# A change to a kernel

A Trainium2 kernel in raw Bass. Each change is traced through the code before it is run; then its result is given, and at the end why.

## The inputs

The reference program's inputs, by name, type and shape:

~~~text
x: float32 [12500, 32]
src: int32 [200000]
dst: int32 [200000]
edge_attr3_2x32: float32 [200000, 2, 32]
L0_gnn_W_l_in: float32 [64, 32]
L0_gnn_b_l_in: float32 [64]
L0_gnn_W_r_in: float32 [64, 32]
L0_gnn_W_l_out: float32 [32, 64]
L0_gnn_b_l_out: float32 [32]
L0_gnn_W_r_out: float32 [32, 64]
L1_gnn_W1: float32 [32, 32]
L1_gnn_b1: float32 [32]
L1_gnn_W2s: float32 [32, 64]
L1_gnn_b2s: float32 [64]
L1_gnn_W2d: float32 [32, 64]
L1_gnn_b2d: float32 [64]
L1_gnn_attn: float32 [1, 2, 32]
~~~

## The kernel

This version passes the check below. Parts that the changes do not touch are left out, as marked.

~~~python
import concourse.bass as bass
from concourse import mybir
from concourse.alu_op_type import AluOpType as ALU
from contextlib import ExitStack
F32 = mybir.dt.float32
I32 = mybir.dt.int32
BF16 = mybir.dt.bfloat16
F16 = mybir.dt.float16
ACT = mybir.ActivationFunctionType
AX = mybir.AxisListType
DVE_ENGINE = [mybir.EngineType.DVE]
SP_ENGINE = [mybir.EngineType.SP]
P = 128
# ... lines 14 to 17 left out
SLOTS = 4
SG = 2
ST = SG * K
IG = SLOTS * SG
F = 32
HID = 64
H = 2
ROW = HID + H
PART = 7
BEFORE = 3
SROWS = 64
BIG = 1.0e38
EPS = 1e-5
# ... lines 31 to 41 stand in the diff
        tile = 0
        for span, tiles, per_block, per_bank in CLASSES:
            for _ in range(tiles // per_block):
                block, first = len(self.blocks), len(self.units)
                banks, step = [], 2 if span == per_bank else 1
                for t in range(tile, tile + per_block, step):
                    item = len(self.items)
                    self.items.append({"tiles": list(range(t, t + step)), "span": span, "first": None})
# ... lines 50 to 52 left out
                for u in range(len(banks) // 2):
                    pair = banks[2 * u:2 * u + 2]
                    for item, _, _ in pair:
                        if self.items[item]["first"] is None:
                            self.items[item]["first"] = len(self.units)
                        self.items[item]["last"] = len(self.units)
                    self.units.append({"banks": pair, "block": block, "column": 2 * u * per_bank,
                                       "per_bank": per_bank})
# ... lines 61 to 83 stand in the diff
                n += 1
        assert n == count
        return at
# ... lines 87 to 89 left out
    rows = groups // K
# ... lines 91 to 96 left out
class Link:
    def __init__(self, engine, sem):
        self.engine, self.sem, self.count, self.base = engine, sem, 0, 0
    def __call__(self, instruction):
        instruction.then_inc(self.sem, 1)
        self.count += 1
        self.engine.wait_ge(self.sem, self.base + self.count)
    def iteration(self, i, per_iteration, before):
        self.base, self.count = i * per_iteration + before, 0
    def after(self, total):
# ... lines 107 to 109 left out
def build(nc, x, src, dst, edge_attr, wl_in, bl_in, wr_in, wl_out, bl_out, wr_out,
          w1, b1, w2s, b2s, w2d, b2d, attn, out):
    N, E = x.shape[0], src.shape[0]
    IT, G, J, NCH = sizes(N, E)
    LONG = K * GROUP
    NK = NCH * K
    FULLJ, RESTJ = E // LONG, E % LONG
    assert J <= P and RESTJ % K == 0 and N % K == 0
    y_dram = nc.dram_tensor("y_scratch", (NCH * GROUP, F), F32, kind="Internal").ap()
# ... lines 119 to 126 left out
    def skewed(engine, chunks, lags, step, unroll=2, peel=0):
# ... lines 128 to 137 left out
    with ExitStack() as whole:
        def sb(name, shape, dt=F32, ctx=whole):
            return ctx.enter_context(nc.sbuf_tensor(name, shape, dt))
        by_slot = {stage: [whole.enter_context(nc.semaphore(f"{stage}_gathered{s}")) for s in range(SLOTS)]
                   for stage in ("sum_x", "sum_y", "scores")}
        alone = {stage: whole.enter_context(nc.semaphore(f"{stage}_gathered"))
                 for stage in ("all_x", "all_y", "scores", "messages")}
        spent = []
        def new_sem(ctx, name):
            sem = ctx.enter_context(nc.semaphore(name))
            spent.append(sem.num)
            return sem
# ... lines 150 to 152 left out
                def _(dve):
                    dve.sem_clear(range(min(spent), max(spent) + 1))
            spent.clear()
        ident = sb("ident", [P, P])
# ... lines 157 to 161 left out
        w_out_t = sb("w_out_t", [HID, HID])
# ... lines 163 to 165 left out
        scratch = sb("scratch", [P, 16400])
# ... lines 167 to 172 left out
        head = Head()
        HB, T1 = len(head.blocks), HEAD_TILES
        JH = -(-T1 // 16)
# ... lines 176 to 181 stand in the diff
        head_key, at = scratch[:, at:at + HT], at + HT
        head_low, at = scratch[:, at:at + HT], at + HT
        count_up, at = scratch[:, at:at + WIDEST * NK // 2].bitcast(F16), at + WIDEST * NK // 2
        sums, at = scratch[:, at:at + 2 * F].rearrange("p (w f) -> p w f", w=2), at + 2 * F
        places, at = scratch[:, at:at + 2 * WINDOW].rearrange("p (w q) -> p w q", w=2), at + 2 * WINDOW
        lows, at = scratch[:, at:at + RING * P].bitcast(BF16).rearrange("p (i w q) -> p i w q", i=RING, w=2), at + RING * P
        assert at <= 16400
        flat_rest = rest[:, :, :, :].rearrange("p c k f -> p (c k) f")
# ... lines 190 to 194 left out
        flat_nodes = nodes[:, :, :, :].rearrange("p c k f -> p (c k) f")
        with ExitStack() as ctx:
# ... lines 197 to 206 left out
            w_rows = sb("w_rows", [HID, 4, HID], F32, ctx)
# ... lines 208 to 214 left out
            lowest = sb("lowest", [P, 1], F32, ctx)
            bad = sb("bad", [P, 5], F32, ctx)
            steps = scratch[:, 3 * LONG:4 * LONG]
# ... lines 218 to 224 stand in the diff
            start_row, limit_row = spare[0:1, 0:HT], spare[0:1, HT:2 * HT]
            of_class = lambda at: spare[0:1, at:at + len(CLASSES) * P].rearrange("a (c q) -> a c q", q=P)
            within_f = of_class(2 * HT)
            within_i, spread_i = (scratch[0:rows, at:at + len(CLASSES) * P].bitcast(I32)
# ... lines 229 to 258 left out
            turned = new_sem(ctx, "turned")
            turned_used = new_sem(ctx, "turned_used")
            w_turned = new_sem(ctx, "w_turned")
# ... lines 262 to 268 left out
            def _(pool):
# ... lines 270 to 277 left out
                pool.iota(count_i, [[1, WIDEST * NK]], base=0, channel_multiplier=0).then_inc(within_made, 1)
# ... lines 279 to 281 left out
                for i, (span, _, per_block, _) in enumerate(CLASSES):
                    pool.iota(spread_i[:, i, 0:per_block * span].rearrange("p (t d) -> p t d", d=span),
                              [[1, per_block], [0, span]], base=0, channel_multiplier=-1).then_inc(within_made, 1)
# ... lines 285 to 321 left out
            def _(act):
# ... lines 323 to 340 left out
                for span, tiles, per_block, _ in CLASSES:
                    blocks = tiles // per_block
# ... lines 343 to 349 left out
            def _(dve):
                link = Link(dve, link_sem)
                last = min(96, FULLJ // 32 * 32)
# ... lines 353 to 366 left out
                dve.wait_ge(turned, 1)
# ... lines 368 to 370 left out
                dve.wait_ge(turned, 2)
# ... lines 372 to 394 left out
                for span, tiles, per_block, _ in CLASSES:
                    blocks = tiles // per_block
# ... lines 397 to 414 left out
                dve.wait_ge(within_made, 3 + 2 * len(CLASSES))
                dve.tensor_copy(count_up, count_i)
                dve.tensor_scalar(spread_f, spread_i, 0, None, ALU.is_equal)
                dve.wait_ge(columns_loaded, len(CLASSES) * 16)
# ... lines 419 to 421 left out
                link(dve.tensor_copy(within[:, :], ps_w[:, 0, 0:len(CLASSES)]))
                link(dve.tensor_copy(head_rel[:, :], ps_w[:, 1, 0:HB]))
                b = 0
# ... lines 425 to 431 stand in the diff
                dve.memset(mark[:, :], 1.0).then_inc(head_placed, 1)
                dve.wait_ge(win_spread, 1)
# ... lines 434 to 470 left out
                for first in (0, ROW):
                    link(dve.tensor_tensor(linear[:, :], w_node[:, first:first + HID], attn_whole[0:F + 1, :], ALU.mult))
                    link(dve.tensor_scalar(linear[:, :], linear[:, :], SLOPE, None, ALU.mult))
                    link(dve.tensor_reduce(w_node[:, first + HID:first + ROW],
                                           linear[:, :].rearrange("p (h f) -> p h f", h=H), AX.X, ALU.add))
# ... lines 476 to 483 stand in the diff
                for which in range(2):
                    if which:
# ... lines 486 to 490 left out
                    t.then_inc(turned, 1)
# ... lines 492 to 506 left out
                pe.matmul(ps_s[:, 1, 0:T1 - 512], ones[0:1, :], limit_row[0:1, 512:T1], start=True, stop=True)\
                  .then_inc(limits_spread, 1)
                pe.wait_ge(within_ready, 1)
                for i in range(len(CLASSES)):
# ... lines 511 to 517 stand in the diff
                pe.matmul(ps_w[:, 1, 0:HB], ones[0:1, :], head_win_f[0:1, :], start=True, stop=True)\
                  .then_inc(head_spread, 1)
                pe.wait_ge(head_placed, 1)
# ... lines 521 to 536 stand in the diff
                cells = ring[:, 0:RING * WIDEST * NK].rearrange("p (i q) -> p i q", i=RING)
                ps_c = [ctx.enter_context(nc.psum_tensor(f"{tag}_ps_c{i}", [P, 2, 512], F32)) for i in range(2)]
                ps_d = ctx.enter_context(nc.psum_tensor(f"{tag}_ps_d", [P, 512], F32))
                ps_w = ctx.enter_context(nc.psum_tensor(f"{tag}_ps_w", [2 * F, 512], F32))
# ... lines 541 to 550 stand in the diff
                    for i in range(slots):
                        s = i % SLOTS
                        if i >= SLOTS:
                            pool.wait_ge(summed, i - SLOTS + 1)
                        pool.sem_inc(opened, 1)
                        for t in range(ST):
                            g, k = (n0 + i) * SG + t // K, t % K
                            pool.indirect_dma_start(
# ... lines 559 to 569 stand in the diff
                            part = u // 4
                            act.activation(parts[:, :, part * F:(part + 1) * F], carry, ACT.Copy).then_inc(cut, 1)
                        c, odd = divmod(u - TURN, 2)
                        if values is not None and 0 <= c < NCH and not odd:
                            act.wait_ge(turned, c + 1)
                            act.activation(table_a[F:2 * F, c * GROUP:(c + 1) * GROUP]
                                           .rearrange("f (p k) -> f k p", k=K),
                                           ps_w[F:2 * F, :].rearrange("f (k p) -> f k p", k=K), ACT.Copy)\
# ... lines 578 to 583 stand in the diff
                        act.activation(
                            counts[:, b % 2, :, unit["column"]:unit["column"] + 2 * q]
                            .rearrange("p a (h d) -> p h a d", h=2),
                            ps_c[u % 2][:, :, 0:q * NK].rearrange("p h (d a) -> p h a d", a=NK),
# ... lines 588 to 602 stand in the diff
                        if values is not None and 0 <= c < NCH and not odd:
                            if c:
                                pe.wait_ge(placed, c)
                            for k in range(K):
# ... lines 607 to 625 stand in the diff
                                pe.wait_ge(head_added, b)
                            pe.matmul(ps_w[0:F, 0:WINDOW], sums[0:columns, b % 2, :], places[0:columns, b % 2, :],
                                      start=True, stop=True).then_inc(windowed, 1)
                        for i in taken.get(step, ()):
                            pe.wait_ge(onehot_ready, i + 1)
                            if i >= 2:
                                pe.wait_ge(tail_added, (i - 1) * SG)
# ... lines 633 to 637 left out
                            m.then_inc(summed, 1)
                @block.vector
                def _(dve):
                    def make_onehot(i):
                        if i >= 2:
                            dve.wait_ge(summed, i - 1)
                        dve.tensor_tensor(
                            onehot[:, i % 2, :, :], wide(iota[:, :], 1, [P, ST, WINDOW]),
                            wide(dst_rel[:, (n0 + i) * SG:(n0 + i + 1) * SG, :].rearrange("p g k -> p (g k)"), 2,
# ... lines 647 to 654 stand in the diff
                                              head_key[:, tile:tile + 1], None, ALU.is_equal)
# ... lines 656 to 668 stand in the diff
                            dve.wait_ge(cut, step // 4 + 1)
# ... lines 670 to 685 stand in the diff
                            dve.wait_ge(windowed, b + 1)
                            if tail:
                                dve.wait_ge(tail_added, tail)
                            if b:
                                dve.wait_ge(head_added, b)
                            to = table_a[0:F, bass.ds(first, WINDOW)]
                            dve.tensor_tensor(to, to, ps_w[0:F, 0:WINDOW], ALU.add).then_inc(head_added, 1)
                            added = b + 1
                        for i in taken.get(step, ()):
                            if i + 1 < slots:
                                make_onehot(i + 1)
                            if i % SLOTS == 0:
                                last = min(G, (n0 + i + SLOTS) * SG)
# ... lines 699 to 701 left out
                            dve.wait_ge(summed, i + 1)
                            for g in range(SG):
                                if tail:
                                    dve.wait_ge(tail_added, tail)
                                if added:
                                    dve.wait_ge(head_added, added)
                                to = table_a[0:F, bass.ds(starts[i % SLOTS * SG + g], WINDOW)]
                                dve.tensor_tensor(to, to, ps_g[i % 2][:, g, :], ALU.add).then_inc(tail_added, 1)
# ... lines 710 to 717 left out
        def done(engine, instruction, sem, count):
            instruction.then_inc(sem, 1)
            engine.wait_ge(sem, count)
        def general_sum(tag, rows, table, slots, fill):
            with ExitStack() as ctx:
                rel = sb(f"{tag}_rel", [P, ST], F32, ctx)
                ps = ctx.enter_context(nc.psum_tensor(f"{tag}_ps", [rows, WINDOW], F32))
                sem = lambda n: new_sem(ctx, f"{tag}_{n}")
                zeroed, begun, dst_in, asked, onehot_ready, summed, added, stepped = map(sem, (
# ... lines 727 to 736 left out
                def _(sp):
                    def body(n, left):
                        sp.wait_ge(asked, n + 1)
                        sp.dma_start(rel[:, :], dcol_dram[:, bass.ds(n * ST, ST)]).then_inc(dst_in, 16)
                        programs["sync"](sp, n, left)
                    over(sp, body)
                @block.gpsimd
                def _(pool):
                    def body(n, left):
                        programs["gpsimd"](pool, n)
                    over(pool, body)
                @block.scalar
                def _(act):
                    def body(n, left):
                        programs["scalar"](act, n)
                    if "scalar" in programs:
                        over(act, body)
                @block.tensor
                def _(pe):
                    def body(n, left):
                        pe.wait_ge(programs["filled"], (n + 1) * programs["signals"])
                        pe.sem_inc(begun, 1)
                        with pe.Fori(0, NB) as b:
                            pe.wait_ge(onehot_ready, n * NB + b + 1)
                            for t in range(ST):
                                m = pe.matmul(ps[:, :], gath[:, 0, t, 0:rows], onehot[:, 0, t, :],
                                              start=(t == 0), stop=(t == ST - 1))
                            m.then_inc(summed, 1)
                    over(pe, body)
# ... lines 766 to 812 left out
                def _(sp):
                    with only_if_general(sp):
                        with sp.Fori(0, NS) as n:
                            sp.wait_ge(asked, n + 1)
                            sp.dma_start(near[:, :], dcol_dram[:, bass.ds(n * ST, ST)]).then_inc(dst_in, 16)
                        sp.wait_ge(scored, 1)
                        sp.dma_start(e_dram.rearrange("(g p k) h -> p g (k h)", p=P, k=K),
                                     general_e.rearrange("p g k h -> p g (k h)")).then_inc(stored, 16)
                        sp.wait_ge(stored, 16)
                @block.gpsimd
                def _(pool):
                    with only_if_general(pool):
                        with pool.Fori(0, NS) as n:
                            pool.wait_ge(indices, n + 1)
                            pool.sem_inc(opened, 1)
                            for end, table in enumerate((fs_dram, fd_dram)):
                                for t in range(ST):
                                    pool.indirect_dma_start(
                                        out=gath[:, end, t, 0:table.shape[1]], out_offset=None, in_=table,
                                        in_offset=bass.IndirectOffsetOnAxis(ap=idx_buf[:, end, t:t + 1], axis=0),
                                    ).then_inc(gathered, 16)
# ... lines 834 to 855 left out
        def general_softmax():
            with ExitStack() as ctx:
# ... lines 858 to 872 left out
                def _(sp):
                    with only_if_general(sp):
                        for s in passes:
                            with sp.Fori(0, J) as q:
                                sp.wait_ge(s["asked"], q + 1)
                                sp.dma_start(scratch[:, 0:H * LONG],
                                             e_dram.rearrange("(j q) h -> j (q h)", q=LONG)[bass.ds(q, 1), :]
                                             .to_broadcast([P, H * LONG])).then_inc(s["rows_in"], 16)
                                sp.dma_start(dst_all, drow_dram[bass.ds(q, 1), :].to_broadcast([P, LONG]))\
                                  .then_inc(s["rows_in"], 16)
                        sp.wait_ge(stats_ready, 1)
                        sp.dma_start(nd_dram.rearrange("(b p) c -> p b c", p=P), stats[:, :, :]).then_inc(stored, 16)
                        sp.wait_ge(stored, 16)
                @block.scalar
                def _(act):
                    with only_if_general(act):
                        s = passes[1]
                        with act.Fori(0, J) as q:
                            with act.Fori(0, NB) as b:
                                act.wait_ge(s["centred"], q * NB + b + 1)
                                act.activation(val, val, ACT.Exp).then_inc(s["exp"], 1)
                @block.gpsimd
                def _(pool):
                    with only_if_general(pool):
                        pool.iota(idx_buf[:, 0, 0:1], [[0, 1]], base=0, channel_multiplier=1).then_inc(number_in, 1)
                @block.vector
                def _(dve):
                    link = Link(dve, link_sem)
                    with only_if_general(dve):
# ... lines 902 to 905 left out
                        for which, s in enumerate(passes):
                            with dve.Fori(0, J) as q:
# ... lines 908 to 911 left out
                                with dve.Fori(0, NB) as b:
# ... lines 913 to 918 left out
                                    sums = stats[:, bass.ds(b, 1), H:2 * H].rearrange("p b h -> p (b h)")
# ... lines 920 to 923 left out
                                    op, kept = (ALU.add, sums) if which else (ALU.max, tops)
                                    done(dve, dve.tensor_reduce(found[:, :], val, AX.X, op), s["found"], step)
                                    done(dve, dve.tensor_tensor(kept, kept, found[:, :], op), s["kept"], step)
                                    done(dve, dve.tensor_scalar(number[:, :], number[:, :], float(P), None, ALU.add),
                                         s["stepped"], step)
                        sums = stats[:, :, H:2 * H]
# ... lines 930 to 932 left out
        def messages():
            gathered = alone["messages"]
            def fill(ctx, asked):
                near = sb("general_near", [P, ST], F32, ctx)
                exps = sb("general_exps", [P, ST, H], F32, ctx)
                weight = sb("general_weight", [P, ST, H], F32, ctx)
                sem = lambda n: new_sem(ctx, f"gm_{n}")
                near_in, indices, opened, filled, r_in, link_sem, less, exp_done, centred, msg_exp = map(sem, (
# ... lines 941 to 945 left out
                def on_sync(sp, n, left):
                    sp.dma_start(near[:, :], dcol_dram[:, bass.ds(n * ST, ST)]).then_inc(near_in, 16)
                    for g in range(SG):
                        parts = min(P, max(0, left - g * GROUP) // K)
# ... lines 950 to 969 left out
                def on_vector(dve, n):
# ... lines 971 to 990 left out
                    dve.tensor_tensor(heads(en), heads(en), over(weight[:, :, :]), ALU.mult).then_inc(centred, 1)
                    dve.wait_ge(msg_exp, n + 1)
                    link(dve.tensor_reduce(weight[:, :, :], heads(en), AX.X, ALU.add))
                    link(dve.reciprocal(weight[:, :, :], weight[:, :, :]))
                    dve.tensor_tensor(heads(en), heads(en), over(weight[:, :, :]), ALU.mult).then_inc(filled, 1)
                return {"vector": on_vector, "gpsimd": on_gpsimd, "sync": on_sync, "scalar": on_scalar,
                        "filled": filled, "signals": 1}
# ... lines 998 to 1004 stand in the diff
            y_sb, left = (scratch[:, i * NK * F:(i + 1) * NK * F].rearrange("p (a f) -> p a f", f=F) for i in range(2))
            hid = scratch[0:HID, at:at + 2 * GROUP].rearrange("p (w k q) -> p w k q", w=2, k=K)
            ps_h = [ctx.enter_context(nc.psum_tensor(f"ps_h{i}", [HID, K, P], F32)) for i in range(2)]
            ps_y = [ctx.enter_context(nc.psum_tensor(f"ps_y{i}", [P, K, HID], F32)) for i in range(2)]
            sem = lambda n: new_sem(ctx, f"n0_{n}")
            h_summed, h_ready, y_summed, y_used, y_stored, cut, less = map(
                sem, ("h_summed", "h_ready", "y_summed", "y_used", "y_stored", "cut", "less"))
# ... lines 1012 to 1054 left out
            def _(dve):
                def take_off(g, part):
                    rows = spans[g]
                    dve.wait_ge(cut, g * 3 + part + 1)
                    dve.tensor_tensor(left[:, rows, :], (left if part else y_sb)[:, rows, :],
                                      parts[:, rows, part * F:(part + 1) * F], ALU.subtract).then_inc(less, 1)
# ... lines 1061 to 1071 left out
            def _(pool):
                for c in range(NCH):
                    pool.wait_ge(h_summed, c + 1)
                    pool.memset(table_a[0:F, c * GROUP:(c + 1) * GROUP], 0.0)
            @block.sync
            def _(sp):
                for g in range(len(spans)):
                    sp.wait_ge(y_used, (g + 1) * SPAN)
                    sp.dma_start(y_dram[g * SPAN * GROUP:(g + 1) * SPAN * GROUP, :]
# ... lines 1081 to 1087 stand in the diff
        def layer_norm(dve, act_sqrt, sqrt_done, link, v, work, mean, var, result):
            link(dve.tensor_reduce(mean[:, :], v, AX.X, ALU.add))
# ... lines 1090 to 1097 left out
        with ExitStack() as ctx:
# ... lines 1099 to 1105 left out
            sem = lambda n: new_sem(ctx, f"n1_{n}")
            (staged, bias_loaded, turned, link_sem, var_ready, sqrt_done, x1_ready, x_turned, x_copied, f_summed,
             f_copied, r_copied) = map(sem, (
                "staged", "bias_loaded", "turned", "link", "var_ready", "sqrt_done", "x1_ready", "x_turned",
                "x_copied", "f_summed", "f_copied", "r_copied"))
            stored = [sem(f"stored{i}") for i in range(2)]
            flat_rest = rest[:, :, :, :].rearrange("p c k f -> p (c k) f")
            with ExitStack() as part:
# ... lines 1114 to 1116 left out
                def _(sp):
                    sp.dma_start(bl_out_b[:, :], bl_out.rearrange("(a f) -> a f", a=1).to_broadcast([P, F]))\
                      .then_inc(bias_loaded, 16)
                    sp.wait_ge(bias_loaded, 16)
                @block.tensor
                def _(pe):
                    for c in range(NCH):
                        for k in range(K):
                            t = pe.transpose(ps[:, c * K + k, :], table_a[0:F, c * GROUP + k:(c + 1) * GROUP:K],
                                             ident[0:F, 0:F])
                    t.then_inc(turned, 1)
                @block.scalar
                def _(act):
                    act.wait_ge(var_ready, 1)
                    act.activation(var[:, :], var[:, :], ACT.Sqrt).then_inc(sqrt_done, 1)
                @block.vector
                def _(dve):
                    link = Link(dve, link_sem)
                    link(dve.tensor_tensor(flat_nodes, flat_nodes, flat_rest, ALU.add))
                    dve.wait_ge(bias_loaded, 16)
                    link(dve.tensor_tensor(flat_nodes, flat_nodes, wide(bl_out_b[:, :], 1, [P, NK, F]), ALU.add))
                    dve.wait_ge(turned, 1)
                    link(dve.tensor_tensor(flat_nodes, flat_nodes, ps[:, :, :], ALU.add))
                    layer_norm(dve, var_ready, sqrt_done, link, flat_nodes, work, mean, var, flat_nodes)
                    dve.memset(xt[F:F + 1, :, :, :], 1.0)
# ... lines 1142 to 1197 left out
            def _(pool):
                pool.memset(table_a[0:HID, :], 0.0)
                pool.memset(e_tab[:, :, :, :], 0.0)
            @block.sync
            def _(sp):
                def step(c, par, lo, hi):
                    if inside(NCH, lo, hi, 0):
                        sp.wait_ge(f_copied, c + 1)
                        for which, table in enumerate((fs_dram, fd_dram)):
                            sp.dma_start(table[bass.ds(c * GROUP, GROUP), :].rearrange("(p k) f -> p (k f)", k=K),
                                         fsd[:, par, which, :, :].rearrange("p k f -> p (k f)")).then_inc(stored[par], 16)
                skewed(sp, NCH, 0, step)
                sp.wait_ge(stored[0], (NCH + 1) // 2 * 32)
                sp.wait_ge(stored[1], NCH // 2 * 32)
# ... lines 1212 to 1243 left out
            weight = sb("weight", [P, SLOTS, ST * H], F32, ctx)
            bias = sb("bias", [P, SLOTS, ST * H], F32, ctx)
            total = sb("total", [P, SLOTS, ST * H], F32, ctx)
            ends = sb("ends", [P, 4], F32, ctx)
# ... lines 1248 to 1256 left out
            def sem(n):
                return new_sem(ctx, f"e_{n}")
# ... lines 1259 to 1261 left out
            onehot_ready, opened = sem("onehot_ready"), sem("opened")
# ... lines 1263 to 1271 left out
             added) = map(sem, ("multiplied", "top_ready", "bias_ready", "exp_done", "sum_ready", "rec_ready",
                                "msg_ready", "oh_msg_ready", "summed", "added"))
# ... lines 1274 to 1729 left out
        with ExitStack() as ctx:
# ... lines 1731 to 1742 left out
            def _(pe):
                for g, rows in enumerate(spans):
                    if g >= 4:
                        pe.wait_ge(taken_in, g - 3)
                    for i, a in enumerate(range(rows.start, rows.stop)):
                        c, k = divmod(a, K)
                        to = ps[g % 4 * 2 + i // 16][:, i % 16 * F:(i % 16 + 1) * F]
                        m = pe.matmul(to, table_a[0:HID, c * GROUP + k:(c + 1) * GROUP:K], w1_twice[:, :], start=True,
                                      stop=True)
                    m.then_inc(projected, 1)
            @block.scalar
            def _(act):
                for g, rows in enumerate(spans):
                    act.wait_ge(var_ready, g + 1)
                    act.activation(var[:, rows], var[:, rows], ACT.Sqrt).then_inc(sqrt_done, 1)
            @block.vector
            def _(dve):
                link = Link(dve, link_sem)
                def centre(g, rows):
                    v, m = flat_rest[:, rows, :], mean[:, rows]
                    dve.wait_ge(projected, g + 1)
                    for half, lo, hi in ((0, 0, 16), (1, 16, SPAN * K)):
                        part = flat_rest[:, rows.start + lo:rows.start + hi, :]
                        added = dve.tensor_tensor(part, part, ps[g % 4 * 2 + half][:, 0:(hi - lo) * F]
# ... lines 1767 to 1786 left out
            def _(sp):
                full, sent = N // GROUP, 0
                for g in range(len(spans)):
                    lo, hi = g * SPAN, min((g + 1) * SPAN, full)
                    sp.wait_ge(out_ready, g + 1)
                    sp.dma_start(out[lo * GROUP:hi * GROUP, :].rearrange("(c p k) f -> p c (k f)", p=P, k=K),
                                 nodes[:, lo:hi, :, :].rearrange("p c k f -> p c (k f)")).then_inc(stored, 16)
                    sent += 16
                left = (N - full * GROUP) // K
                sp.dma_start(out[full * GROUP:N, :].rearrange("(p k) f -> p (k f)", k=K),
                             nodes[0:left, full, :, :].rearrange("p k f -> p (k f)")).then_inc(stored, 16)
                sp.wait_ge(stored, sent + 16)
# ... lines 1799 to 1801 left out
def kernel(**inputs):
# ... lines 1803 to 1807 left out
    for name in _INS:
        a = np.ascontiguousarray(inputs[name])
        arrays[f"in_{name}"] = a
        args.append(nc.dram_tensor(f"in_{name}", a.shape, mybir.dt.from_np(a.dtype), kind="ExternalInput").ap())
# ... lines 1812 to 1814 left out
~~~

## The check

Each version is built for the chip and then run in the instruction-level simulator with its race detector on. The run must end, and the outputs must be finite and agree with the reference within bounds. A version can fail by a data race, a semaphore race, a deadlock, NaN or inf, wrong values, a read of memory that it has not written, or a refusal by the build. The simulator fills memory that was never written with NaN and refuses most reads of bytes that still belong to an earlier tile.

## Change 1, to the kernel above

~~~diff
--- before.py
+++ after.py
@@ -31,11 +31,13 @@
 SLOPE = 0.2
 CLAMPED = "set-up clamps the starts"
 NOWHERE = 1 << 20
-CLASSES = ((4, 224, 32, 4), (8, 288, 16, 4), (12, 280, 10, 4), (16, 56, 8, 4))
+CLASSES = ((4, 224, 32, 4), (8, 288, 16, 4), (12, 280, 10, 4), (16, 184, 8, 4))
+FIRST_TILES = 848
 HEAD_TILES = sum(tiles for _, tiles, _, _ in CLASSES)
 WIDEST = max(span for span, _, _, _ in CLASSES)
 RING = 4
 LEAD = 2
+QUARTERS = 4
 class Head:
     def __init__(self):
         self.blocks, self.units, self.items = [], [], []
@@ -61,23 +63,40 @@
                 self.blocks.append({"tile": tile, "tiles": per_block, "span": span, "columns": per_block * span,
                                     "first": first, "end": len(self.units)})
                 tile += per_block
-        self.steps = len(self.units) + 8
-        self.products, self.parts_at, self.window_at, self.add_at = {}, {}, {}, {}
-        for b, block in enumerate(self.blocks):
-            after = block["end"]
-            if b + 1 < len(self.blocks):
-                length = self.blocks[b + 1]["end"] - after - 2
+        self.first_blocks = sum(block["tile"] < FIRST_TILES for block in self.blocks)
+class Plan:
+    def __init__(self, head, read, blocks):
+        self.read, self.blocks = read, head.blocks[:blocks]
+        self.first_unit = head.blocks[read]["first"]
+        self.first_item = head.units[self.first_unit]["banks"][0][0]
+        self.end_unit = head.blocks[blocks - 1]["end"]
+        self.end_item = head.units[self.end_unit - 1]["banks"][1][0] + 1
+        self.products, self.parts_at, self.window_at, self.add_at, self.unit_at = {}, {}, {}, {}, {}
+        self.weight = [2350.0] * (QUARTERS * read)
+        for b in range(read):
+            for i in range(QUARTERS):
+                self.products.setdefault(b * QUARTERS + i, []).append((b, i, QUARTERS))
+            self.ends(b, (b + 1) * QUARTERS)
+        for u in range(self.first_unit, self.end_unit):
+            self.unit_at[len(self.weight)] = u
+            self.weight.append(900.0)
+        for b in range(read, blocks):
+            after = QUARTERS * read + head.blocks[b]["end"] - self.first_unit
+            if b + 1 < blocks:
+                length = head.blocks[b + 1]["end"] - head.blocks[b]["end"] - 2
             else:
                 length = 4
             for i in range(length):
                 self.products.setdefault(after + i, []).append((b, i, length))
-            self.parts_at.setdefault(after + length + 1, []).append(b)
-            self.window_at.setdefault(after + length + 2, []).append(b)
-            self.add_at.setdefault(after + length + 3, []).append(b)
+            self.ends(b, after + length + 1)
+        self.steps = len(self.weight) + 8
+    def ends(self, b, after):
+        self.parts_at.setdefault(after, []).append(b)
+        self.window_at.setdefault(after + 1, []).append(b)
+        self.add_at.setdefault(after + 2, []).append(b)
     def slots(self, count):
-        weight = [2 * unit["per_bank"] for unit in self.units]
-        whole, at, n, done = sum(weight), {}, 0, 0
-        for u, w in enumerate(weight):
+        whole, at, n, done = sum(self.weight), {}, 0, 0
+        for u, w in enumerate(self.weight):
             done += w
             while n < count and done * (count + 1.5) >= whole * (n + 1.5):
                 at.setdefault(u, []).append(n)
@@ -176,6 +195,7 @@
         assert T1 % ST == 0 and NK * 5 <= 512
         HT = JH * 16
         COUNTS = NK * P
+        count_dram = nc.dram_tensor("count_scratch", (head.first_blocks, P, NK * P), BF16, kind="Internal").ap()
         head_win = sb("head_win", [1, HB], I32)
         head_rel = sb("head_rel", [P, HB])
         at = COUNTS
@@ -218,7 +238,7 @@
             reach = scratch[:, 4 * LONG:4 * LONG + G * K]
             bad_row = sb("bad_row", [1, P], F32, ctx)
             ps_t = ctx.enter_context(nc.psum_tensor("ps_t", [P, 16, P], F32))
-            ps_w = ctx.enter_context(nc.psum_tensor("ps_w", [P, 8, 64], F32))
+            ps_w = ctx.enter_context(nc.psum_tensor("ps_w", [P, 4, 128], F32))
             ps_b = ctx.enter_context(nc.psum_tensor("ps_b", [P, 512], F32))
             ps_s = ctx.enter_context(nc.psum_tensor("ps_starts", [P, 2, 512], F32))
             spare = e_tab[:, :, :, :].rearrange("p g k h -> p (g k h)")[:, len(CLASSES) * P:]
@@ -425,7 +445,7 @@
                 for i, (span, tiles, per_block, _) in enumerate(CLASSES):
                     blocks = tiles // per_block
                     columns = head_rel[0:per_block * span, b:b + blocks]
-                    dve.scalar_tensor_tensor(columns, ps_w[0:per_block * span, 6, b:b + blocks],
+                    dve.scalar_tensor_tensor(columns, ps_w[0:per_block * span, 3, b:b + blocks],
                                              within[0:per_block * span, i:i + 1],
                                              columns, ALU.add, ALU.subtract)
                     b += blocks
@@ -476,8 +496,8 @@
                 dve.wait_ge(w_turned, 1)
                 dve.tensor_copy(w_in_t[0:F, :], ps_w[0:F, 2, 0:HID])
                 dve.tensor_copy(w_in_t[F:2 * F, :], ps_w[F:2 * F, 2, 0:HID])
-                dve.tensor_copy(w_out_t[:, 0:F], ps_w[0:HID, 4, 0:F])
-                dve.tensor_copy(w_out_t[:, F:HID], ps_w[0:HID, 5, 0:F])
+                dve.tensor_copy(w_out_t[:, 0:F], ps_w[0:HID, 2, HID:HID + F])
+                dve.tensor_copy(w_out_t[:, F:HID], ps_w[0:HID, 2, HID + F:2 * HID])
             @block.tensor
             def _(pe):
                 pe.wait_ge(rows_ready, 1)
@@ -511,7 +531,7 @@
                     pe.transpose(ps_w[:, 0, i:i + 1], within_f[0:1, i, :], ident[0:1, 0:1])
                 b = 0
                 for i, (span, tiles, per_block, _) in enumerate(CLASSES):
-                    pe.matmul(ps_w[0:per_block * span, 6, b:b + tiles // per_block],
+                    pe.matmul(ps_w[0:per_block * span, 3, b:b + tiles // per_block],
                               spread_f[0:per_block, i, 0:per_block * span],
                               column_f[0:per_block, b:b + tiles // per_block], start=True, stop=True)
                     b += tiles // per_block
@@ -521,16 +541,20 @@
                 pe.wait_ge(w_loaded, 15 * 16)
                 pe.transpose(ps_w[0:F, 2, 0:HID], w_rows[0:HID, 0, 0:F], ident[0:HID, 0:HID])
                 pe.matmul(ps_w[F:2 * F, 2, 0:HID], w_rows[0:HID, 1, 0:F], ident[0:HID, 0:HID], start=True, stop=True)
-                pe.transpose(ps_w[0:HID, 4, 0:F], w_rows[0:F, 2, :], ident[0:F, 0:F])
-                pe.transpose(ps_w[0:HID, 5, 0:F], w_rows[0:F, 3, :], ident[0:F, 0:F]).then_inc(w_turned, 1)
+                pe.transpose(ps_w[0:HID, 2, HID:HID + F], w_rows[0:F, 2, :], ident[0:F, 0:F])
+                pe.transpose(ps_w[0:HID, 2, HID + F:2 * HID], w_rows[0:F, 3, :], ident[0:F, 0:F]).then_inc(w_turned, 1)
                 pe.wait_ge(win_ready, 1)
                 pe.matmul(ps_b[:, 0:G], ones[0:1, :], win_f[0:1, :], start=True, stop=True).then_inc(win_spread, 1)
                 pe.wait_ge(bad_ready, 1)
                 pe.transpose(ps_b[0:1, 0:P], bad[:, 3:4], ident[:, :]).then_inc(bad_turned, 1)
         TURN = 150
-        def segment_sum_pass(tag, table_dram, values, carry):
-            n0, slots = T1 // ST, IT * SLOTS - T1 // ST
-            taken = head.slots(slots)
+        def segment_sum_pass(tag, table_dram, values, carry, plan, store):
+            done = plan.blocks[-1]["tile"] + plan.blocks[-1]["tiles"]
+            n0, slots = done // ST, IT * SLOTS - done // ST
+            taken = plan.slots(slots)
+            read = plan.read
+            def kept_before(b):
+                return head.blocks[b]["end"] - plan.first_unit
             with ExitStack() as ctx:
                 counts = scratch[:, 0:COUNTS].bitcast(BF16).rearrange("p (w a q) -> p w a q", w=2, a=NK)
                 ring = e_tab[:, :, :, :].rearrange("p g k h -> p (g k h)").bitcast(BF16)
@@ -541,10 +565,15 @@
                 ps_g = [ctx.enter_context(nc.psum_tensor(f"{tag}_ps_g{i}", [F, K, WINDOW], F32)) for i in range(2)]
                 sem = lambda n: new_sem(ctx, f"{tag}_{n}")
                 gathered = by_slot[tag]
+                def product_of(b):
+                    return ps_c[1][:, 1, 0:3 * F] if b < read and b % 2 else ps_d[:, 0:3 * F]
                 opened, padded, cells_made, counted, kept, cut, less, multiplied, summed_up, windowed, \
-                    head_added, onehot_ready, summed, tail_added, turned, placed = map(sem, (
+                    head_added, onehot_ready, summed, tail_added, turned, placed, quarter_used = map(sem, (
                         "opened", "padded", "cells_made", "counted", "kept", "cut", "less", "multiplied",
-                        "summed_up", "windowed", "head_added", "onehot_ready", "summed", "tail_added", "turned", "placed"))
+                        "summed_up", "windowed", "head_added", "onehot_ready", "summed", "tail_added", "turned", "placed",
+                        "quarter_used"))
+                stored = [sem(f"stored{w}") for w in range(2)]
+                loaded = [sem(f"loaded{q}") for q in range(2 * QUARTERS)]
                 block = ctx.enter_context(nc.Block())
                 @block.gpsimd
                 def _(pool):
@@ -559,11 +588,29 @@
                                 out=gath[:, s, t, 0:F], out_offset=None, in_=table_dram,
                                 in_offset=bass.IndirectOffsetOnAxis(ap=src_idx[:, g, k:k + 1], axis=0),
                             ).then_inc(gathered[s], 16)
+                @block.sync
+                def _(sp):
+                    for b in range(len(plan.blocks) if store else 0):
+                        sp.wait_ge(kept, kept_before(b))
+                        sp.dma_start(count_dram[b, :, :], counts[:, b % 2, :, :].rearrange("p a q -> p (a q)"))\
+                          .then_inc(stored[b % 2], 16)
+                    for w in range(2 if store else 0):
+                        sp.wait_ge(stored[w], (len(plan.blocks) + 1 - w) // 2 * 16)
+                    for b in range(read):
+                        for i in range(QUARTERS):
+                            if b >= 2 and i == QUARTERS - 1:
+                                sp.wait_ge(multiplied, b - 1)
+                            elif b >= 2:
+                                sp.wait_ge(quarter_used, (b - 2) * (QUARTERS - 1) + i + 1)
+                            rows = slice(NK * i // QUARTERS, NK * (i + 1) // QUARTERS)
+                            sp.dma_start(counts[:, b % 2, rows, :].rearrange("p a q -> p (a q)"),
+                                         count_dram[b, :, rows.start * P:rows.stop * P])\
+                              .then_inc(loaded[b % 2 * QUARTERS + i], 16)
                 @block.scalar
                 def _(act):
                     if values is not None:
                         act.activation(parts[:, :, 0:F], values, ACT.Copy).then_inc(cut, 1)
-                    for u, unit in enumerate(head.units):
+                    for u, unit in enumerate(head.units[plan.first_unit:plan.end_unit]):
                         b, q = unit["block"], unit["per_bank"]
                         if values is not None and u in (4, 8):
                             act.wait_ge(less, u // 4)
@@ -578,6 +625,8 @@
                                .then_inc(placed, 1)
                         if b >= 2:
                             act.wait_ge(multiplied, b - 1)
+                            if store:
+                                act.wait_ge(stored[b % 2], b // 2 * 16)
                         else:
                             act.wait_ge(padded, 1)
                         act.wait_ge(counted, u + 1)
@@ -588,15 +637,18 @@
                             ACT.Copy).then_inc(kept, 1)
                 @block.tensor
                 def _(pe):
-                    for step in range(head.steps):
-                        if step < len(head.units):
-                            unit = head.units[step]
+                    for step in range(plan.steps):
+                        if step in plan.unit_at:
+                            unit = head.units[plan.unit_at[step]]
+                            u = plan.unit_at[step] - plan.first_unit
                             q = unit["per_bank"]
-                            pe.wait_ge(cells_made, unit["banks"][1][0] + 1)
-                            if step >= 2:
-                                pe.wait_ge(kept, step - 1)
+                            pe.wait_ge(cells_made, unit["banks"][1][0] + 1 - plan.first_item)
+                            if u >= 2:
+                                pe.wait_ge(kept, u - 1)
+                            elif read and u == 1:
+                                pe.wait_ge(summed_up, read // 2 * 2)
                             for h, (item, i, at) in enumerate(unit["banks"]):
-                                m = pe.matmul(ps_c[step % 2][:, h, 0:q * NK], lows[:, item % RING, i, :],
+                                m = pe.matmul(ps_c[u % 2][:, h, 0:q * NK], lows[:, item % RING, i, :],
                                               cells[:, item % RING, at * NK:(at + q) * NK], start=True, stop=True)
                             m.then_inc(counted, 1)
                         c, odd = divmod(step - TURN + 2, 2)
@@ -607,19 +659,26 @@
                                 m = pe.matmul(ps_w[F:2 * F, k * P:(k + 1) * P], values[:, c * K + k, :], ident[:, :],
                                               start=True, stop=True)
                             m.then_inc(turned, 1)
-                        for b, i, length in head.products.get(step, ()):
+                        for b, i, length in plan.products.get(step, ()):
                             if i == 0:
-                                pe.wait_ge(kept, head.blocks[b]["end"])
+                                if b >= read:
+                                    pe.wait_ge(kept, kept_before(b))
                                 if values is not None:
                                     pe.wait_ge(cut, 3)
-                                if b >= 1:
+                                if b > read:
                                     pe.wait_ge(summed_up, b)
+                                elif b >= 2:
+                                    pe.wait_ge(summed_up, b - 1)
+                            if b < read:
+                                pe.wait_ge(loaded[b % 2 * QUARTERS + i], b // 2 * 16 + 16)
                             for a in range(NK * i // length, NK * (i + 1) // length):
-                                m = pe.matmul(ps_d[:, 0:3 * F], counts[:, b % 2, a, :], parts[:, a, :],
+                                m = pe.matmul(product_of(b), counts[:, b % 2, a, :], parts[:, a, :],
                                               start=(a == 0), stop=(a == NK - 1))
                             if i == length - 1:
                                 m.then_inc(multiplied, 1)
-                        for b in head.window_at.get(step, ()):
+                            elif b < read:
+                                m.then_inc(quarter_used, 1)
+                        for b in plan.window_at.get(step, ()):
                             columns = head.blocks[b]["columns"]
                             pe.wait_ge(summed_up, b + 1)
                             if b >= 1:
@@ -647,8 +706,8 @@
                                  [P, ST, WINDOW]), ALU.is_equal).then_inc(onehot_ready, 1)
                     def make_cells(n):
                         item = head.items[n]
-                        if n >= RING:
-                            dve.wait_ge(counted, head.items[n - RING]["last"] + 1)
+                        if n - RING >= plan.first_item:
+                            dve.wait_ge(counted, head.items[n - RING]["last"] + 1 - plan.first_unit)
                         for i, tile in enumerate(item["tiles"]):
                             width = item["span"] * NK
                             dve.tensor_scalar(cells[:, n % RING, i * width:(i + 1) * width], count_up[:, 0:width],
@@ -656,13 +715,15 @@
                             d = dve.tensor_scalar(lows[:, n % RING, i, :], count_up[:, 0:P],
                                                   head_low[:, tile:tile + 1], None, ALU.is_equal)
                         d.then_inc(cells_made, 1)
-                    unused = scratch[:, 0:COUNTS].rearrange("p (c q) -> p c q", q=P // 2)
-                    dve.memset(unused[:, :, 60:], 0.0).then_inc(padded, 1)
-                    made, starts = 0, []
+                    if not read:
+                        unused = scratch[:, 0:COUNTS].rearrange("p (c q) -> p c q", q=P // 2)
+                        dve.memset(unused[:, :, 60:], 0.0).then_inc(padded, 1)
+                    made, starts = plan.first_item, []
                     added, tail = 0, 0
                     make_onehot(0)
-                    for step in range(head.steps):
-                        while made < len(head.items) and head.items[made]["first"] <= step + LEAD:
+                    for step in range(plan.steps):
+                        while made < plan.end_item and head.items[made]["first"] <= (
+                                step + LEAD - read * QUARTERS + plan.first_unit):
                             make_cells(made)
                             made += 1
                         if values is not None and step in (1, 5):
@@ -670,16 +731,16 @@
                             part = step // 4
                             dve.tensor_tensor(carry, values if part == 0 else carry,
                                               parts[:, :, part * F:(part + 1) * F], ALU.subtract).then_inc(less, 1)
-                        for b in head.parts_at.get(step, ()):
+                        for b in plan.parts_at.get(step, ()):
                             dve.wait_ge(multiplied, b + 1)
                             if b >= 2:
                                 dve.wait_ge(windowed, b - 1)
                             columns = head.blocks[b]["columns"]
                             dve.tensor_scalar(places[0:columns, b % 2, :], iota[0:columns, :],
                                               head_rel[0:columns, b:b + 1], None, ALU.is_equal)
-                            dve.tensor_reduce(sums[0:columns, b % 2, :], ps_d[0:columns, 0:3 * F]
+                            dve.tensor_reduce(sums[0:columns, b % 2, :], product_of(b)[0:columns, :]
                                               .rearrange("p (w f) -> p f w", w=3), AX.X, ALU.add).then_inc(summed_up, 1)
-                        for b in head.add_at.get(step, ()):
+                        for b in plan.add_at.get(step, ()):
                             first = nc.values_load_multi_w_load_instructions(
                                 head_win[0:1, b:b + 1], engines=DVE_ENGINE, min_val=0, max_val=N,
                                 skip_runtime_bounds_check_because=CLAMPED)[1][0]
@@ -998,7 +1059,7 @@
             return fill
         early = whole.enter_context(ExitStack())
         parts = sb("parts", [P, NK, 3 * F], BF16, early)
-        segment_sum_pass("sum_x", x, flat_nodes, flat_rest)
+        segment_sum_pass("sum_x", x, flat_nodes, flat_rest, Plan(head, 0, head.first_blocks), True)
         general_sum("all_x", F, table_a, E, gathering("all_x", x, F))
         with ExitStack() as ctx:
             at = 2 * NK * F
@@ -1081,7 +1142,7 @@
                                  .rearrange("(c p k) f -> p c (k f)", p=P, k=K),
                                  y_sb[:, spans[g], :].rearrange("p (c k) f -> p c (k f)", k=K)).then_inc(y_stored, 16)
                 sp.wait_ge(y_stored, 16 * len(spans))
-        segment_sum_pass("sum_y", y_dram, None, None)
+        segment_sum_pass("sum_y", y_dram, None, None, Plan(head, head.first_blocks, HB), False)
         general_sum("all_y", F, table_a, E, gathering("all_y", y_dram, F))
         early.close()
         reset_semaphores()
~~~

### Trace

1. Hunks in order.
- Constants: last class grows from 56 to 184 tiles; `FIRST_TILES = 848`, `QUARTERS = 4`.
- `Head`/`Plan`: the schedule moves to `Plan(head, read, blocks)`, with products, ends, `unit_at` and weights.
- `count_dram`: BF16 DRAM scratch, one row per first block.
- Set-up `ps_w`: `[P, 8, 64]` becomes `[P, 4, 128]`; slot 6 becomes 3, slots 4 and 5 go into slot 2.
- Pass: `product_of`, `quarter_used`, `stored[2]`, `loaded[8]`, a new sync program; ACT, PE and DVE waits rebased.
- Callers: `sum_x` computes and stores; `sum_y` reads the first blocks back.

2. Sizes. Tiles are 224+288+280+184 = 976, blocks 7+18+28+23 = 76. The first 60 blocks end at tile 224+288+280+56 = 848, so `first_blocks` = 60 and the cut falls on a block edge. 976 % 8 = 0. `T1 - 512` = 464 fits the second 512 of `ps_s`. `n0` is 106 in pass one and 122 in pass two, both whole slots.

3. Do grown set-up rows fit? `HT` = 61·16 = 976. `spare` holds 2·976 + 512 = 2464 columns, where 2208 was needed. Its size depends on `G`, which the printed lines do not give; `last = min(96, FULLJ // 32 * 32)` fits an edge count near 200000 (G about 391, 3128 columns less 512 = 2616). `head_key` and `head_low` grow by 256 columns together, under `assert at <= 16400`. With NK = 80 the sum is about 10240+1952+640+64+512 plus the windows, well below. Deciding sizes are left out, but nothing printed overflows.

4. Set-up PSUM. 4·128 fp32 is still one bank. HB = 76 would not fit a 64-wide slot and fits 128. Slot 2 takes columns 0:64 from the first pair and 64:96, 96:128 from the other two; writers `HID:HID + F` and `HID + F:2 * HID` match DVE's reads. No accumulation is open, so `start=True` clearing the bank's bits costs nothing (the Trainium skill's PSUM page: bits are cleared, not data). PE still waits `head_placed` before slot 2, after DVE has read slots 1 and 3. Bank total: 4+1+1+2 = 8.

5. Pass one, read = 0. `first_unit` = 0, units 7·16+18·16+28·15+7·16 = 932. `kept_before(0)` = 16. SP waits kept 16 and stores slot 0 to `stored[0]`. Does ACT overwrite it early? Block 2 waits `multiplied` 1 and `stored[0]` ≥ 16; block 3 waits `stored[1]` ≥ 16; block 58 waits 29·16. Block b+2's store cannot be issued until ACT has passed that wait, so only one DMA is in flight per semaphore, as the DMA page demands. Final waits are 30·16 on each. Closed.

6. Are stored bytes all written? Blocks of span 12 fill 120 columns; the pad memset writes 120..127 of both slots, and ACT waits `padded` for blocks 0 and 1 before `kept`. Later blocks leave finite old counts there, and only `0:columns` of the product is read. Closed by `act.wait_ge(padded, 1)`.

7. Pass two schedule. Steps 0..239 hold 60·4 quarters; units follow, 23·16 = 368 of them. Block 59: products 236..239, parts 240, window 241, add 242. Block 60: `after` = 240+16 = 256, length 14, products 256..269, parts 271. The weight total is 240·2350+368·900 = 895200; at the last step the slot inequality holds for n = count-1, so the assert passes.

8. Quarter loads. Blocks 0 and 1 load without waits into both slots of scratch; earlier `y_sb` stores were waited for through `y_stored`, and SP had waited on the count stores. Block 2, quarter 0 waits `quarter_used` ≥ 1, quarter 2 ≥ 3, quarter 3 `multiplied` ≥ 1. PE raises `quarter_used` three times a block, so block 0 gives 1..3; block 59 waits 57·3+1 = 172 for quarter 0, which block 57 supplies. PE waits `loaded[b % 2 * 4 + i]` ≥ 16·(b//2+1): 16 for 0 and 1, 480 for 59. Quarter bounds `NK * i // 4` agree in both programs. Can a later DMA fill an earlier wait? No: the next DMA on that semaphore follows PE's consumption.

9. Product banks. Of the blocks read back, even ones use `ps_d`, odd ones `ps_c[1][:, 1]`. Block 2 waits `summed_up` 1, that is block 0 reduced; block 3 waits 2. While DVE reads one bank PE writes the other. At the change, block 60 waits `summed_up` 59, the reduction of block 58, the last `ps_d` user; block 61 waits 61. Does counting clash with block 59's product? Unit 0 uses `ps_c[0]`; unit 1 waits `summed_up` 60, the reduction of 59. Closed by `pe.wait_ge(summed_up, read // 2 * 2)`.

10. Can that wait deadlock? DVE reduces 59 at step 240, needing `multiplied` 60 (PE step 239) and `windowed` 58 (PE step 233). Unit 1 stands at PE step 241, and DVE's step 240 needs nothing from PE's step 241. Its cells use `first <= step + 2 - 240 + first_unit`, so the first item is built at step 238. A slot taken at step 240 is served by PE in that same step. No cycle.

11. Rebased counts. `cells_made` subtracts `first_item`, and `made` starts there. The fifth item waits for the first's `last` + 1 - `first_unit` = 2 counted units, reached long before. ACT block 60 waits `multiplied` 59, freeing slot 0. It skips `padded` since b ≥ 60; pass two never raises it, and span-16 blocks fill all 128 columns. `kept_before(60)` = 16 matches.

12. DVE side. `sums[b % 2]` and `places` reuse waits `windowed` b-1; window b waits `head_added` b. Adds at 4(b+1)+2 stay in block order. `parts` is written in the preceding block of programs for pass two, where `values` is None, so no `cut` is expected.

13. Legality and semaphores. The DMAs move SBUF and DRAM only, both sides BF16 on SP, rows of NK·P contiguous elements. Each pass adds 11 semaphores; the allocator lines are left out.

14. Weighing. No fault follows from the printed lines. The riskiest new access is the odd product in `ps_c[1]` against unit 1's counting, closed by the `summed_up` 60 wait; next the quarter loads, closed by `quarter_used` and `multiplied`. Left-out set-up sizes keep some doubt. The forecast is a pass.

Verdict before the run: it passes the check (chance of passing: 77 in 100).

### Result

The version passed the check. It also gave the right result on a Trainium2 chip.

## Why change 1 passed

A near version failed with a data race:

~~~text
PsumBankConflict: PSUM bank conflict (core 0): DVE READ(sum_y_ps_c1) and the earlier PE WRITE(sum_y_ps_c1) both use PSUM bank 3, partitions 0-31, and nothing orders them: the earlier instruction is PE instruction #15439 and engine DVE is only synchronized with PE instructions through #15435.
Prior Instruction I-34083 :  PE Matmult out=[dt.float32@sum_y_ps_c1_set+512:[[1024, 128], [1, 400]]] in=[dt.bfloat16@e_tab_set+1200:[[7344, 128], [1, 400]], dt.bfloat16@scratch_set+31744:[[32800, 128], [1, 128]]] start_tensor_calc=True stop_tensor_calc=True tile_size=(128, 128) tile_position=(0, 0)  update:S[sum_y_counted]++1
[cut]
~~~

From that version to this one:

~~~diff
--- before.py
+++ after.py
@@ -646,6 +646,6 @@
                             if u >= 2:
                                 pe.wait_ge(kept, u - 1)
-                            elif read:
-                                pe.wait_ge(summed_up, read - 1)
+                            elif read and u == 1:
+                                pe.wait_ge(summed_up, read // 2 * 2)
                             for h, (item, i, at) in enumerate(unit["banks"]):
                                 m = pe.matmul(ps_c[u % 2][:, h, 0:q * NK], lows[:, item % RING, i, :],
~~~

The easiest place to break is where the blocks read back give way to the counted ones in `sum_y`. `product_of(b)` puts an odd read block's product into `ps_c[1][:, 1, 0:3 * F]`, and counting unit 1 writes the same bank as `ps_c[u % 2][:, h, 0:q * NK]` with h = 1.

Block 59 is the last odd read block, so DVE's `tensor_reduce` of it must end before unit 1 writes. The line `pe.wait_ge(summed_up, read // 2 * 2)` asks for 60, reached only once block 59 is reduced; unit 0 writes `ps_c[0]` and needs no such wait.

The near version waited for `read - 1` = 59, which block 58's reduction already meets. Its message names a DVE read of `sum_y_ps_c1` and a PE write at `sum_y_ps_c1_set+512`, the second half, updating `sum_y_counted`. The moving operand at `e_tab_set+1200` fits unit 1: first item 736 sits in ring slot 0, and the bank from column 12 starts at 12·100. The message does not name the unit or block, but the near version's wait for 59 already covers the reduction of every odd block before 59, so the read left unordered is block 59's.

The rule comes from the message, and the Trainium skill's PSUM page agrees: two engines on one bank and quadrant must be ordered. The wait cannot hang, because block 59's reduction waits for `multiplied` 60 and `windowed` 58, both from earlier PE steps, and none of DVE's waits ahead of it needs PE's step 241.

The trace in hindsight. The forecast was right, and step 9 decided it, with step 10 excluding a cycle.

Step 3, "With NK = 80", is false: the message's width of 400 over `per_bank` 4 gives NK = 100. The terms it sums are then 12800+1952+800+64+512 = 16128, so "well below" is false too: 272 columns remain for `2 * WINDOW`.

Step 7, "23·16 = 368", is false: 76-60 = 16 blocks remain, so 256 units, and "895200" should be 564000+230400 = 794400. The slot inequality still holds.

Step 3's `spare` size rested on left-out lines; the message's `e_tab` row of 7344 bf16 is 3672 fp32, leaving 3160 for 2464. Step 13 rested on left-out allocator lines, and its "rows of NK·P contiguous elements" is true of the stores only: each load moves a quarter of such a row. The pass settles the set-up sizes.

To carry over. When a product is alternated into a PSUM bank that another phase also writes, work out which block last used that bank, and check that the first writer of the next phase waits for that block's reader and not the one before it.
